# A change to a kernel

A Trainium2 kernel in Tile for eight cores. Each change is traced through the code before it is run; then its result is given, and at the end why.

## The inputs

From the reference program:

~~~python
kernel_name = 'mk_prb_d1_jaxref_r4_0bb327'
_drawn_inputs = setup_float32
def setup_float32(seed: int=0):
    np.random.seed(seed)
    _w = jnp.asarray
    def _L0_attn_setup():
        import jax, jax.numpy as jnp
        import numpy as np
        H = 16
        SEG = 512
        DIL = 8
        BLOCK_M = 64
        key = jax.random.key(0)
        k1, k2, k3 = jax.random.split(key, 3)
        B, M, D = (2, 2048, 256)
        x = jax.random.normal(k1, (B, M, D), dtype=jnp.float32)
        Wqkv = jax.random.normal(k2, (3 * D, D), dtype=jnp.float32) * 0.02
        Wout = jax.random.normal(k3, (D, D), dtype=jnp.float32) * 0.02
        return {'x': x, 'Wqkv': Wqkv, 'Wout': Wout}
    _L0_attn_in = _L0_attn_setup()
    def _L0_ffn_setup():
        import jax, jax.numpy as jnp
        import numpy as np
        HIDDEN = 256
        INTER = 1024
        key = jax.random.key(0)
        k1, k2, k3, k4, k5 = jax.random.split(key, 5)
        hidden_states = jax.random.normal(k1, (4, 512, HIDDEN), dtype=jnp.float32)
        W1 = jax.random.normal(k2, (HIDDEN, INTER), dtype=jnp.float32) * (1.0 / np.sqrt(HIDDEN))
        b1 = jax.random.normal(k3, (INTER,), dtype=jnp.float32) * 0.02
        W2 = jax.random.normal(k4, (INTER, HIDDEN), dtype=jnp.float32) * (1.0 / np.sqrt(INTER))
        b2 = jax.random.normal(k5, (HIDDEN,), dtype=jnp.float32) * 0.02
        return {'hidden_states': hidden_states, 'W1': W1, 'b1': b1, 'W2': W2, 'b2': b2}
    _L0_ffn_in = _L0_ffn_setup()
    _d = {'L0_attn_x': _L0_attn_in['x'], 'L0_attn_Wqkv': _L0_attn_in['Wqkv'], 'L0_attn_Wout': _L0_attn_in['Wout'], 'L0_ffn_W1': _L0_ffn_in['W1'], 'L0_ffn_b1': _L0_ffn_in['b1'], 'L0_ffn_W2': _L0_ffn_in['W2'], 'L0_ffn_b2': _L0_ffn_in['b2']}
    _x0 = _d['L0_attn_x']
    _d['L0_attn_x'] = jax.random.normal(jax.random.fold_in(jax.random.key(0), 1), (16, 1024, 256), dtype=_x0.dtype)
    del _x0
    return _d
def setup_float32(seed=0):
    import zlib
    import numpy as np
    out = dict(_drawn_inputs(seed))
    spreads = {}
    factors = {'L0_attn_Wqkv': 5.357, 'L0_attn_Wout': 5.332, 'L0_ffn_b1': 4.93, 'L0_ffn_b2': 3.541}
    for name, (base, spread) in spreads.items():
        noise = np.random.default_rng([zlib.crc32(name.encode()), seed]).standard_normal(out[name].shape)
        drawn = base * np.exp(spread * noise) if base else spread * noise
        out[name] = jnp.asarray(drawn.astype(out[name].dtype))
    for name, factor in factors.items():
        out[name] = (out[name] * factor).astype(out[name].dtype)
    return out
def setup_inputs():
    return {k: jnp.asarray(v).astype(jnp.bfloat16) for k, v in setup_float32(0).items()}
~~~

## The kernel

This version passes the check below.

~~~python
import numpy as np
import ml_dtypes
import concourse.bass as bass
import concourse.tile as tile
from concourse import mybir
from concourse.libnrt import ArmIdentity, get_dma_mask_from_physical
BF = mybir.dt.bfloat16
F32 = mybir.dt.float32
ACT = mybir.ActivationFunctionType
ALU = mybir.AluOpType
AX = mybir.AxisListType
NSEG = 4
NJ = 4
D = 256
INTER = 1024
PA = {ArmIdentity(k, n=128).logical: ArmIdentity(k, n=128).pa for k in range(128)}
ORDER = """
vbd:G warm:A bn_0_0:D bn_0_2:D rs_0_0:A wqt_0:P0 xn_0_0:D rs_0_2:A xn_0_1:D wqe_0:A xt_0_0:P1
xn_0_3:D xn_0_2:D bn_1_0:D xte_0_0:A xt_0_1:P2 wqt_1:P3 xte_0_1:A wqe_1:A qq_0_1:P0 b1t:P1
qq_0_0:P2 rs_1_0:G b1e:D qqe_0_1:A bn_2_0:D f1_0_7:P3 qqe_0_0:A kk_0:P1 f1_0_0:P0 kke_0:A
f1_0_2:P2 xn_1_3:G f1e_0_7:A sc_0_1_0:P0 xn_1_2:D sc_0_0_1:P1 f1e_0_0:A xn_1_0:D wot:P1
mx_0_1_0:D f1_0_6:P3 xn_1_1:G f1e_0_2:A f1_0_5:P0 f1e_0_6:A f1_0_1:P2 mx_0_0_1:D rs_2_0:G
f1e_0_5:A xt_1:P3 f1e_0_1:A vv_0:P0 sb_0_1_0:D xte_1:A xn_2_1:G f1_0_4:P2 sb_0_0_1:D vve_0:A
sc_0_0_0:P0 woe:A xn_2_3:G kk_1:P3 f1_0_3:P0 f1e_0_4:A kke_1:D sc_0_1_1:P1 mx_0_0_0:D f1e_0_3:A
xn_2_2:G qq_1_0:P1 ex_0_1_0:A f1_1_7:P3 mx_0_1_1:D f1_1_3:P2 xn_2_0:G f1e_1_7:A f1_1_2:P0
qqe_1_0:A sb_0_0_0:D f1_1_6:P3 f1e_1_2:A rd_3_0:G xt_2:P1 f1e_1_6:A rd_0_2:G bn_3_0:D f1_1_4:P0
xte_2:A kb_1:G f1_1_0:P3 rd_0_0:G sc_1_0_1:P0 f1e_1_3:A sb_0_1_1:D f1_2_0:P1 rd_2_2:G f1e_1_4:A
qq_1_1:P2 rd_0_3:G f1e_2_0:A f1_2_6:P0 mx_1_0_1:D rd_0_1:G f1e_1_0:A kk_2:P1 sc_1_0_0:P1
rs_3_0:G qqe_1_1:A f1_1_1:P3 f1e_2_6:D kke_2:A ex_0_1_1:A f1_2_4:P2 mx_1_0_0:D xk_1:G qq_2_0:P1
f1e_1_1:A f2_0_0_0:P0 xk_2:G sb_1_0_1:D qqe_2_0:A f1_2_2:P3 f1e_2_4:A rd_1_2:G f2_0_1_0:P
ex_0_0_0:A sb_1_0_0:D xn_3_0:G ad_0_1:P1 sc_1_1_1:P0 ln_0_1:A an_0_1:P2 mx_1_1_1:D xn_3_3:G
sc_1_1_0:P1 re_0_1:A vv_1:P1 f1e_2_2:A f2_0_0_1:P mx_1_1_0:D rd_1_1:G f2_0_1_1:P vve_1:A
ex_0_0_1:A rd_3_1:G f1_2_5:P3 nm_0_1:D qq_2_1:P1 kb_2:G f1e_2_5:A sb_1_1_0:D ad_0_0:P2 xn_3_1:G
qqe_2_1:A f2_0_2_0:P3 ln_0_0:A sb_1_1_1:D an_0_0:P1 xn_3_2:G re_0_0:A f1_1_5:P2 ex_1_0_0:A
nm_0_0:D sc_2_1_1:P1 sc_2_1_0:P0 rd_2_1:G f2_0_3_0:P mx_2_1_0:D f1e_1_5:A xt_3:P1 rd_3_2:G
ex_1_1_1:A op_0_0:P rd_1_3:G f1_2_3:P2 mx_2_1_1:D xte_3:A rd_3_3:G op_0_1:P op_0_2:P op_0_3:P
rd_1_0:G fi_0_0:D f2_0_2_1:P f1e_2_3:A rd_2_3:G sb_2_1_0:D kk_3:P1 ex_1_1_0:A f1_2_1:P0 rd_2_0:G
qq_3_1:P2 kke_3:A sb_2_1_1:D f2_0_3_1:P f1e_2_1:A kb_3:G f1_3_1:P1 ex_1_0_1:A xk_3:G fi_0_1:D
sc_2_0_0:P0 sc_2_0_1:P1 qqe_3_1:A ad_1_1:P0 mx_2_0_0:D ad_1_0:P3 ln_1_1:A f2_1_2_0:P2 f1e_3_1:A
f2_1_3_0:P mx_2_0_1:D ln_1_0:A f1_3_2:P0 re_1_1:A f2_1_0_0:P1 sb_2_0_0:D f1e_3_2:A qq_3_0:P3
f2_1_2_1:P sb_2_0_1:D qqe_3_0:A an_1_1:P0 re_1_0:A an_1_0:P3 ex_2_1_1:A sc_3_0_1:P0 nm_1_1:D
sc_3_1_1:P1 f2_1_1_0:P nm_1_0:D ex_2_1_0:A vv_3:P0 mx_3_1_1:D f2_1_3_1:P vve_3:A f2_1_1_1:P
ex_2_0_0:A mx_3_0_1:D vv_2:P3 op_1_0:P op_1_1:P ex_2_0_1:A op_1_3:P sb_3_1_1:D f1_2_7:P0 vve_2:A
op_1_2:P f2_1_0_1:P f1e_2_7:A fi_1_1:D ad_2_1:P3 an_2_1:P0 sb_3_0_1:D ln_2_1:A ad_2_0:P2
sc_3_1_0:P1 ln_2_0:A an_2_0:P3 fi_1_0:D re_2_0:A sc_3_0_0:P0 f2_2_2_0:P2 mx_3_1_0:D re_2_1:A
f2_2_3_0:P ex_3_0_1:A f2_2_2_1:P nm_2_1:D f2_2_3_1:P ex_3_1_1:A nm_2_0:D f1_3_6:P1 sb_3_1_0:D
op_2_2:P f1e_3_6:A op_2_3:P f1_3_0:P0 fi_2_1:D f2_2_0_0:P3 ex_3_1_0:A mx_3_0_0:D op_2_0:P
f2_2_0_1:P f1e_3_0:A f2_2_1_0:P sb_3_0_0:D f2_2_1_1:P op_2_1:P f1_3_4:P1 fi_2_0:D ex_3_0_0:A
ad_3_1:P2 f1e_3_4:D f1_3_3:P0 ln_3_1:A ad_3_0:P3 f1e_3_3:D an_3_1:P1 re_3_1:A f1_3_7:P2 ln_3_0:A
nm_3_1:D f1_3_5:P0 re_3_0:A f1e_3_7:D an_3_0:P3 f1e_3_5:A f2_3_1_0:P1 nm_3_0:D f2_3_1_1:P
op_3_1:P f2_3_2_0:P1 fi_3_1:D f2_3_2_1:P op_3_2:P f2_3_3_0:P2 fi_3_2:D f2_3_0_0:P0 f2_3_3_1:P
op_3_3:P f2_3_0_1:P fi_3_3:D op_3_0:P fi_3_0:D
"""
PE_SUB = []
WARM = 7
N_SPLIT, SPLIT = 1, 2
PO_POOLS = "spsp"
def input_shard_spec():
    return {"L0_attn_x": (("core_a", "core_b", "hbm"), None, None)}
def kernel(tc, ins, outs):
    nc = tc.nc
    x, Wqkv, Wout = ins["L0_attn_x"], ins["L0_attn_Wqkv"], ins["L0_attn_Wout"]
    W1, b1, W2, b2 = ins["L0_ffn_W1"], ins["L0_ffn_b1"], ins["L0_ffn_W2"], ins["L0_ffn_b2"]
    out = outs[0]
    xv = x.rearrange("b t d -> (b t) d").rearrange("(s j p) d -> s p j d", s=NSEG, j=NJ, p=128)
    ov = out.rearrange("b t d -> (b t) d").rearrange(
        "(r s j p) d -> s j p r d", r=8, s=NSEG, j=NJ, p=128)
    ident_d = nc.inline_tensor(np.eye(128, dtype=ml_dtypes.bfloat16), name="ident_c")
    p = np.arange(128)
    mask_np = np.stack([((p // 16) % 2 == 0), ((p // 16) % 2 == 1)], axis=1).astype(np.float32)
    mask_d = nc.inline_tensor(mask_np, name="mask_c")
    with (
        tc.sbuf_pool(name="const", bufs=1) as cp,
        tc.sbuf_pool(name="persist", bufs=1) as pp,
        tc.sbuf_pool(name="work", bufs=2) as wp,
        tc.psum_pool(name="ps_sc", bufs=1) as ps_sc,
        tc.psum_pool(name="ps_p", bufs=1) as ps_p,
    ):
        xs = [pp.tile([128, NJ, D], BF, name=f"x{s}") for s in range(NSEG)]
        ident = cp.tile([128, 128], BF, name="ident")
        mask = cp.tile([128, 2], F32, name="mask")
        wqkv_raw = cp.tile([128, 6, D], BF, name="wqkv_raw")
        wout_raw = cp.tile([128, 2, D], BF, name="wout_raw")
        w1 = cp.tile([128, 2, INTER], BF, name="w1")
        w2 = cp.tile([128, 8, D], BF, name="w2")
        b1r = cp.tile([8, 128], BF, name="b1r")
        b2b = cp.tile([128, D], BF, name="b2b")
        wqkv_v = Wqkv.rearrange("(c p) d -> p c d", p=128)
        nc.sync.dma_start(out=xs[0][:, 0:2], in_=xv[0][:, 0:2])
        nc.scalar.dma_start(out=xs[0][:, 2:4], in_=xv[0][:, 2:4])
        nc.sync.dma_start(out=wqkv_raw[:, 0:2], in_=wqkv_v[:, 0:2])
        nc.scalar.dma_start(out=ident[:], in_=ident_d[:, :])
        nc.sync.dma_start(out=wqkv_raw[:, 2:6], in_=wqkv_v[:, 2:6])
        nc.sync.dma_start(out=xs[1][:], in_=xv[1])
        nc.sync.dma_start(out=b1r[:], in_=b1.rearrange("(c p) -> c p", p=128))
        nc.sync.dma_start(out=mask[:], in_=mask_d[:, :])
        nc.sync.dma_start(out=w1[:], in_=W1.rearrange("(c p) i -> p c i", p=128))
        nc.sync.dma_start(out=xs[2][:], in_=xv[2])
        nc.sync.dma_start(out=xs[3][:], in_=xv[3])
        nc.sync.dma_start(out=wout_raw[:], in_=Wout.rearrange("(c p) d -> p c d", p=128))
        nc.sync.dma_start(out=w2[:], in_=W2.rearrange("(c p) d -> p c d", p=128))
        nc.sync.dma_start(out=b2b[:], in_=b2[:].partition_broadcast(128))
        vbd = pp.tile([128, NSEG, 8, 32], BF, name="vbd")
        wqkvT = cp.tile([128, 2, 3 * D], BF, name="wqkvT")
        woutT = cp.tile([128, 2, D], BF, name="woutT")
        b1T = cp.tile([128, 8], F32, name="b1T")
        rx = pp.tile([128, NSEG, 7, NJ, D], BF, name="rx")
        def per_seg(pool, shape, dt, name):
            return [pool.tile(shape, dt, name=f"{name}{s}") for s in range(NSEG)]
        sts = per_seg(pp, [128, NJ, 6], F32, "st")
        mvs = per_seg(pp, [128, NJ, 2], F32, "mv")
        lnvs = per_seg(pp, [128, NJ], F32, "lnv")
        rstds = per_seg(pp, [128, NJ], F32, "rstd")
        xns = per_seg(pp, [128, NJ, D], BF, "xn")
        xnTs = per_seg(pp, [128, 2, 512], BF, "xnT")
        qTs = per_seg(pp, [128, 2, 512], BF, "qT")
        kbds = per_seg(pp, [128, 2, 2, 64], BF, "kbd")
        xbs = per_seg(pp, [128, NJ, D], F32, "xb")
        hTs = per_seg(pp, [128, 8, 512], BF, "hT")
        atTs = qTs
        ofs = xns
        live = {}
        czs = [pp.tile([128, 4, 32], BF, name=f"cz{k}") for k in range(2)] if PE_SUB else []
        wz = xns[NSEG - 1][:].rearrange("p a b -> p (a b)")[:, 0:512]
        mhalf = cp.tile([128, NJ], F32, name="mhalf")
        eps_ln = cp.tile([128, 1], F32, name="eps_ln")
        eps_den = cp.tile([128, 1], F32, name="eps_den")
        onesbd = cp.tile([128, 32], BF, name="onesbd")
        ws = per_seg(pp, [128, 8, 512], BF, "w")
        sds = [pp.tile([128, 1024], BF, name=f"sd{k}") for k in range(4 if PE_SUB else 5)]
        sds.append(wqkv_raw[:].rearrange("p a b -> p (a b)")[:, 0:1024])
        free_sd = list(range(len(sds)))
        def wtile(s):
            return ws[s]
        E = mybir.EngineType
        by_letter = {"P": nc.tensor, "A": nc.scalar, "D": nc.vector, "G": nc.gpsimd}
        banks = [ps_p.tile([128, 512], F32, name=f"p{k}") for k in range(4)]
        scs = [ps_sc.tile([128, 2, 512], F32, name=f"sc{k}") for k in range(2)]
        slot = [0]
        def bank(shape, dt):
            t = banks[slot[0]][:] if dt is F32 else banks[slot[0]][:].bitcast(dt)
            t = t[:, 0:int(np.prod(shape[1:]))]
            return t if len(shape) == 2 else t.rearrange("p (a b) -> p a b", a=shape[1])
        def copy(eng, dst, src):
            (nc.scalar.copy if eng is nc.scalar else nc.vector.tensor_copy)(dst, src)
        def xk(s, dc):
            return xnTs[s][:, dc].rearrange("p (k e) -> p k e", e=8)[:, :, 0]
        def u_warm(eng):
            nc.scalar.preload_act_table_set("natural_log_exp_and_others")
        def u_vbd(eng):
            nc.gpsimd.memset(vbd[:], 0.0)
            nc.gpsimd.memset(onesbd[:], 0.0)
            nc.gpsimd.memset(onesbd[0:64, 0:16], 1.0)
            nc.gpsimd.memset(onesbd[64:128, 16:32], 1.0)
            if PE_SUB:
                for cz in czs:
                    nc.gpsimd.memset(cz[:], 0.0)
        def u_wqt(eng, part):
            e0, e1 = ((0, 2), (2, 6))[part]
            pt = live["wq", part] = bank([128, 2, (e1 - e0) * 128], BF)
            for dc in range(2):
                for ec in range(e0, e1):
                    nc.tensor.transpose(pt[:, dc, (ec - e0) * 128:(ec - e0 + 1) * 128],
                                        wqkv_raw[:, ec, dc * 128:(dc + 1) * 128], ident[:])
        def u_wqe(eng, part):
            e0, e1 = ((0, 2), (2, 6))[part]
            copy(eng, wqkvT[:, :, e0 * 128:e1 * 128], live["wq", part][:])
        def u_b1t(eng):
            live["b1"] = bank([128, 8], BF)
            nc.tensor.transpose(live["b1"][:], b1r[:], ident[0:8, 0:8])
        def u_b1e(eng):
            copy(eng, b1T[:], live["b1"][:])
        def u_wot(eng):
            pt = live["wo"] = bank([128, 2, D], BF)
            for dc in range(2):
                for ec in range(2):
                    nc.tensor.transpose(pt[:, dc, ec * 128:(ec + 1) * 128],
                                        wout_raw[:, ec, dc * 128:(dc + 1) * 128], ident[:])
        def u_woe(eng):
            copy(eng, woutT[:], live["wo"][:])
        def u_bn(eng, s, a):
            b = a + 2 if s == 0 else NJ
            for j in range(a, b):
                nc.vector.bn_stats(sts[s][:, j, :], xs[s][:, j, :])
            for j in range(a, b):
                nc.vector.bn_aggr(mvs[s][:, j, :], sts[s][:, j, :])
        def u_rs(eng, s, a):
            b = a + 2 if s == 0 else NJ
            if eng is nc.scalar:
                nc.scalar.activation(lnvs[s][:, a:b], mvs[s][:, a:b, 1], ACT.Ln, bias=eps_ln[:])
                nc.scalar.activation(rstds[s][:, a:b], lnvs[s][:, a:b], ACT.Exp, scale=-0.5)
            else:
                nc.gpsimd.tensor_scalar(lnvs[s][:, a:b], mvs[s][:, a:b, 1], 1e-5, None, ALU.add)
                nc.gpsimd.tensor_tensor(rstds[s][:, a:b], lnvs[s][:, a:b], mhalf[:, a:b], ALU.pow)
        def u_xn(eng, s, j):
            eng.tensor_scalar(xns[s][:, j, :], xs[s][:, j, :], mvs[s][:, j, 0:1],
                              rstds[s][:, j:j + 1], ALU.subtract, ALU.mult)
        def u_rd(eng, s, j):
            nc.gpsimd.tensor_tensor(xbs[s][:, j, :], xs[s][:, j, :], b2b[:], ALU.add)
        def u_xt(eng, s, h=None):
            j0, j1 = (0, NJ) if h is None else (2 * h, 2 * h + 2)
            pt = live["xt", s, h] = bank([128, 2, (j1 - j0) * 128], BF)
            for j in range(j0, j1):
                for dc in range(2):
                    nc.tensor.transpose(pt[:, dc, (j - j0) * 128:(j - j0 + 1) * 128],
                                        xns[s][:, j, dc * 128:(dc + 1) * 128], ident[:])
        def u_xte(eng, s, h=None):
            dst = xnTs[s][:] if h is None else xnTs[s][:, :, h * 256:(h + 1) * 256]
            copy(eng, dst, live["xt", s, h][:])
        def u_kk(eng, s):
            pk = live["kk", s] = bank([128, 2, 64], F32)
            for c in range(2):
                for dc in range(2):
                    nc.tensor.matmul(pk[:, c, :], wqkvT[:, dc, D + c * 128:D + (c + 1) * 128],
                                     xk(s, dc), start=(dc == 0), stop=(dc == 1))
        def u_kke(eng, s):
            pk = live["kk", s]
            if s > 0:
                kr = live["kr", s] = wp.tile([128, 2, 64], BF, name="kr")
                copy(eng, kr[:], pk[:])
                return
            for h2 in range(2):
                if eng is nc.scalar:
                    eng.activation(kbds[s][:, :, h2, :], pk[:], ACT.Copy, scale=mask[:, h2:h2 + 1])
                else:
                    eng.tensor_scalar(kbds[s][:, :, h2, :], pk[:], mask[:, h2:h2 + 1], None, ALU.mult)
        def u_kb(eng, s):
            nc.gpsimd.tensor_tensor(kbds[s][:], live["kr", s][:].unsqueeze(2).broadcast_to([128, 2, 2, 64]),
                                    mask[:].unsqueeze(1).unsqueeze(3).broadcast_to([128, 2, 2, 64]), ALU.mult)
        def u_qq(eng, s, c):
            pq = live["qq", s, c] = bank([128, 512], F32)
            for dc in range(2):
                nc.tensor.matmul(pq[:], wqkvT[:, dc, c * 128:(c + 1) * 128], xnTs[s][:, dc, :],
                                 start=(dc == 0), stop=(dc == 1))
        def u_qqe(eng, s, c):
            copy(eng, qTs[s][:, c, :], live["qq", s, c][:])
        def u_xk(eng, s):
            live["xk", s] = wp.tile([128, 2, 128], BF, name="xk")
            for h2 in range(2):
                eng.tensor_copy(live["xk", s][:, :, 64 * h2:64 * h2 + 64],
                                xnTs[s][:].rearrange("p c (k e) -> p c k e", e=8)[:, :, :, 0])
        def u_vv(eng, s):
            pv = live["vv", s] = bank([128, 8, 32], F32)
            for dc in range(2):
                if s > 0:
                    nc.tensor.matmul(pv[:].rearrange("p a b -> p (a b)"), live["xk", s][:, dc, :],
                                     wqkvT[:, dc, 2 * D:3 * D], start=(dc == 0), stop=(dc == 1))
                    continue
                for h2 in range(2):
                    nc.tensor.matmul(pv[64 * h2:64 * h2 + 64].rearrange("p a b -> p (a b)"), xk(s, dc),
                                     wqkvT[:, dc, 2 * D:3 * D], start=(dc == 0), stop=(dc == 1))
        def u_vve(eng, s):
            pv = live["vv", s]
            copy(eng, vbd[0:64, s, :, 0:16], pv[0:64, :, 0:16])
            copy(eng, vbd[64:128, s, :, 16:32], pv[64:128, :, 16:32])
        def blocks(sc):
            return sc[:].rearrange("p h (n m) -> p (h n) m", m=64)
        def u_sc(eng, s, c, h):
            sc = live["sc", s, c, h] = scs[slot[0]]
            for k in range(2):
                rows = slice(64 * h + 32 * k, 64 * h + 32 * k + 32)
                nc.tensor.matmul(sc[:, k, :], kbds[s][rows, c].rearrange("p a b -> p (a b)"),
                                 qTs[s][rows, c, :], start=True, stop=(s, c, h) not in PE_SUB)
        def u_mx(eng, s, c, h):
            if (s, c, h) in PE_SUB:
                cm = live["mx", s, c, h] = czs[PE_SUB.index((s, c, h)) % 2]
                dst = cm[:, 2 * h:2 * h + 2, 0:8]
                src = live["sc", s, c, h][:].rearrange("p h (n m) -> p h n m", m=64)
            else:
                cm = live["mx", s, c, h] = wp.tile([128, 16], F32, name="cm", bufs=4)
                dst, src = cm[:], blocks(live["sc", s, c, h])
            nc.vector.tensor_reduce(dst, src, AX.X, ALU.max)
        def u_ct(eng, s, c, h):
            pt = live["ct", s, c, h] = bank([128, 128], BF)
            nc.tensor.transpose(pt[:], live["mx", s, c, h][:].rearrange("p a b -> p (a b)"), ident[:])
        def u_cte(eng, s, c, h):
            cT = live["cT", s, c, h] = wp.tile([128, 128], BF, name="cT", bufs=2)
            rows = slice(64 * h, 64 * h + 64)
            copy(eng, cT[rows, :], live["ct", s, c, h][rows, :])
        def u_cs(eng, s, c, h):
            for k in range(2):
                rows = slice(64 * h + 32 * k, 64 * h + 32 * k + 32)
                nc.tensor.matmul(live["sc", s, c, h][:, k, :], live["cT", s, c, h][rows, :], ind[rows, :],
                                 start=False, stop=True)
        def u_sb(eng, s, c, h):
            live["sd", s, c, h] = free_sd.pop(0)
            sd = live["sb", s, c, h] = sds[live["sd", s, c, h]]
            nc.vector.tensor_tensor(sd[:, 0:1024].rearrange("p (n m) -> p n m", m=64), blocks(live["sc", s, c, h]),
                                    live["mx", s, c, h][:].unsqueeze(2).broadcast_to([128, 16, 64]),
                                    ALU.subtract)
        def u_ex(eng, s, c, h):
            g = c * 4 + 2 * h
            src = (live["sc", s, c, h][:].rearrange("p k m -> p (k m)") if (s, c, h) in PE_SUB
                   else live["sb", s, c, h][:, 0:1024])
            nc.scalar.activation(wtile(s)[:, g:g + 2, :].rearrange("p a b -> p (a b)"), src, ACT.Exp, scale=0.25)
            if (s, c, h) not in PE_SUB:
                free_sd.append(live["sd", s, c, h])
        def u_an(eng, s, c):
            pn = live["an", s, c] = bank([128, 512], F32)
            for k in range(4):
                nc.tensor.matmul(pn[32 * k:32 * k + 32, :], vbd[:, s, 4 * c + k, :], wtile(s)[:, 4 * c + k, :],
                                 start=True, stop=True)
        def u_ad(eng, s, c):
            pd = live["ad", s, c] = bank([128, 512], F32)
            for k in range(4):
                nc.tensor.matmul(pd[32 * k:32 * k + 32, :], onesbd[:], wtile(s)[:, 4 * c + k, :],
                                 start=True, stop=True)
        def u_ln(eng, s, c):
            rec = live["re", s, c] = wp.tile([128, 512], F32, name="rec", bufs=3)
            nc.scalar.activation(rec[:], live["ad", s, c][:], ACT.Ln, bias=eps_den[:])
        def u_re(eng, s, c):
            rec = live["re", s, c]
            nc.scalar.activation(rec[:], rec[:], ACT.Exp, scale=-1.0)
        def u_nm(eng, s, c):
            nc.vector.tensor_tensor(atTs[s][:, c, :], live["an", s, c][:], live["re", s, c][:], ALU.mult)
        def u_f1(eng, s, i):
            ph = live["f1", s, i] = bank([128, 512], F32)
            for dc in range(2):
                nc.tensor.matmul(ph[:], w1[:, dc, i * 128:(i + 1) * 128], xnTs[s][:, dc, :],
                                 start=(dc == 0), stop=(dc == 1))
        def u_f1e(eng, s, i):
            ph = live["f1", s, i]
            if eng is nc.scalar:
                eng.activation(hTs[s][:, i, :], ph[:], ACT.Relu, bias=b1T[:, i:i + 1])
            else:
                eng.tensor_scalar(hTs[s][:, i, :], ph[:], b1T[:, i:i + 1], 0.0, ALU.add, ALU.max)
        def alone(s, j):
            return s == NSEG - 1
        def po(s, j):
            if alone(s, j):
                return live["po", s, j]
            return live["po", s, j // 2][:, j % 2, :]
        def group(s, j, n_mm):
            key = ("grp", s, j if alone(s, j) else j // 2)
            units_left = live.get(key, 3 if alone(s, j) else 6)
            first = key not in live
            live[key] = units_left - 1
            return [(first and k == 0, units_left == 1 and k == n_mm - 1) for k in range(n_mm)]
        def u_f2(eng, s, j, half):
            if half == 0 and alone(s, j):
                live["po", s, j] = (scs[slot[0]][:, 0, 0:D] if PO_POOLS[j] == "s"
                                    else bank([128, D], F32)[:])
            elif half == 0 and j % 2 == 0:
                live["po", s, j // 2] = bank([128, 2, D], F32)
            for k, (start, stop) in enumerate(group(s, j, 4)):
                i = 4 * half + k
                nc.tensor.matmul(po(s, j), hTs[s][:, i, j * 128:(j + 1) * 128], w2[:, i, :],
                                 start=start, stop=stop)
        def u_op(eng, s, j):
            for dc, (start, stop) in enumerate(group(s, j, 2)):
                nc.tensor.matmul(po(s, j), atTs[s][:, dc, j * 128:(j + 1) * 128], woutT[:, dc, :],
                                 start=start, stop=stop)
        def u_fi(eng, s, j):
            if s == NSEG - 1:
                nc.vector.tensor_tensor(ofs[s][:, j, :], po(s, j), xbs[s][:, j, :], ALU.add)
            else:
                js = slice(j * 2, j * 2 + 2)
                nc.vector.tensor_tensor(ofs[s][:, js, :], live["po", s, j][:], xbs[s][:, js, :], ALU.add)
        units = {k[2:]: f for k, f in list(locals().items()) if k.startswith("u_")}
        done = []
        with tc.manual_schedule(engines={E.PE, E.Activation, E.DVE, E.Pool}):
            nc.vector.memset(wz, 0.0)
            nc.gpsimd.memset(mhalf[:], -0.5)
            nc.gpsimd.memset(eps_ln[:], 1e-5)
            nc.gpsimd.memset(eps_den[:], 1e-10)
            pz = scs[0]
            def keep_warm(n):
                for k in range(n):
                    nc.tensor.matmul(pz[:, k % 2, :], wz[:, 0:128], wz, start=True, stop=True)
            keep_warm(WARM)
            for unit in ORDER.split():
                name, letter = unit.split(":")
                letter, slot[0] = letter[0], int(letter[1:] or 0)
                kind, *idx = name.split("_")
                units[kind](by_letter[letter], *map(int, idx))
                if name == "xt_0_1":
                    keep_warm(1)
                if kind == "fi":
                    done.append(tuple(map(int, idx)))
        pieces = []
        for n, (s, j) in enumerate(done):
            j0, j1 = (j, j + 1) if s == NSEG - 1 else (2 * j, 2 * j + 2)
            cuts = SPLIT if n >= len(done) - N_SPLIT else 1
            for q in range(cuts):
                pieces.append((s, j0, j1, q * 128 // cuts, (q + 1) * 128 // cuts))
        with tc.collective(replica_groups=[list(range(8))], shared_outs=[rx[:]], sems=len(pieces)) as cc:
            for arm in tc.SwitchCoreId([mybir.EngineType.Pool, mybir.EngineType.SP], n=128):
                r = arm.logical % 8
                base = arm.logical - r
                me = PA[arm.logical]
                if r == 0:
                    total = 0
                    for q in range(1, 8):
                        total += bin(get_dma_mask_from_physical(PA[base + q].phys, me.phys)).count("1")
                    cc.wait_entry_barrier(synchronizes=[rx[:]])
                    for k, (s, a, b, p0, p1) in enumerate(pieces):
                        if p0 == 0:
                            for j in range(a, b):
                                nc.sync.dma_start(out=ov[s, j][:, 0], in_=ofs[s][:, j])
                        cc.wait_inc(cc.sems[k], total, acquire=[rx[p0:p1, s, :, a:b]])
                        for j in range(a, b):
                            nc.sync.dma_start(out=ov[s, j][p0:p1, 1:8], in_=rx[p0:p1, s, :, j])
                else:
                    dst = PA[base]
                    for k, (s, a, b, p0, p1) in enumerate(pieces):
                        cc.remote_dma(rx[p0:p1, s, r - 1, a:b], ofs[s][p0:p1, a:b], remote_sem=cc.sems[k],
                                      pid=dst.pnc, routing_id=dst.rid,
                                      dma_engine_mask=get_dma_mask_from_physical(me.phys, dst.phys))
~~~

## The check

Each version is built for the chip and then run in the instruction-level simulator with its race detector on. The run must end, and the outputs must be finite and agree with the reference within bounds. A version can fail by a data race, a semaphore race, a deadlock, NaN or inf, wrong values, a read of memory that it has not written, or a refusal by the build. The simulator fills memory that was never written with NaN and refuses most reads of bytes that still belong to an earlier tile. Tile gives a tile its slot at its first write; tiles of one tag take their slots in the order in which the code first writes them, while other ready work may be reordered; a deadlock over slots is found when the kernel is built.

## Change 1, to the kernel above

~~~diff
--- before.py
+++ after.py
@@ -15,41 +15,41 @@
 INTER = 1024
 PA = {ArmIdentity(k, n=128).logical: ArmIdentity(k, n=128).pa for k in range(128)}
 ORDER = """
-vbd:G warm:A bn_0_0:D bn_0_2:D rs_0_0:A wqt_0:P0 xn_0_0:D rs_0_2:A xn_0_1:D wqe_0:A xt_0_0:P1
-xn_0_3:D xn_0_2:D bn_1_0:D xte_0_0:A xt_0_1:P2 wqt_1:P3 xte_0_1:A wqe_1:A qq_0_1:P0 b1t:P1
-qq_0_0:P2 rs_1_0:G b1e:D qqe_0_1:A bn_2_0:D f1_0_7:P3 qqe_0_0:A kk_0:P1 f1_0_0:P0 kke_0:A
-f1_0_2:P2 xn_1_3:G f1e_0_7:A sc_0_1_0:P0 xn_1_2:D sc_0_0_1:P1 f1e_0_0:A xn_1_0:D wot:P1
-mx_0_1_0:D f1_0_6:P3 xn_1_1:G f1e_0_2:A f1_0_5:P0 f1e_0_6:A f1_0_1:P2 mx_0_0_1:D rs_2_0:G
-f1e_0_5:A xt_1:P3 f1e_0_1:A vv_0:P0 sb_0_1_0:D xte_1:A xn_2_1:G f1_0_4:P2 sb_0_0_1:D vve_0:A
-sc_0_0_0:P0 woe:A xn_2_3:G kk_1:P3 f1_0_3:P0 f1e_0_4:A kke_1:D sc_0_1_1:P1 mx_0_0_0:D f1e_0_3:A
-xn_2_2:G qq_1_0:P1 ex_0_1_0:A f1_1_7:P3 mx_0_1_1:D f1_1_3:P2 xn_2_0:G f1e_1_7:A f1_1_2:P0
-qqe_1_0:A sb_0_0_0:D f1_1_6:P3 f1e_1_2:A rd_3_0:G xt_2:P1 f1e_1_6:A rd_0_2:G bn_3_0:D f1_1_4:P0
-xte_2:A kb_1:G f1_1_0:P3 rd_0_0:G sc_1_0_1:P0 f1e_1_3:A sb_0_1_1:D f1_2_0:P1 rd_2_2:G f1e_1_4:A
-qq_1_1:P2 rd_0_3:G f1e_2_0:A f1_2_6:P0 mx_1_0_1:D rd_0_1:G f1e_1_0:A kk_2:P1 sc_1_0_0:P1
-rs_3_0:G qqe_1_1:A f1_1_1:P3 f1e_2_6:D kke_2:A ex_0_1_1:A f1_2_4:P2 mx_1_0_0:D xk_1:G qq_2_0:P1
-f1e_1_1:A f2_0_0_0:P0 xk_2:G sb_1_0_1:D qqe_2_0:A f1_2_2:P3 f1e_2_4:A rd_1_2:G f2_0_1_0:P
-ex_0_0_0:A sb_1_0_0:D xn_3_0:G ad_0_1:P1 sc_1_1_1:P0 ln_0_1:A an_0_1:P2 mx_1_1_1:D xn_3_3:G
-sc_1_1_0:P1 re_0_1:A vv_1:P1 f1e_2_2:A f2_0_0_1:P mx_1_1_0:D rd_1_1:G f2_0_1_1:P vve_1:A
-ex_0_0_1:A rd_3_1:G f1_2_5:P3 nm_0_1:D qq_2_1:P1 kb_2:G f1e_2_5:A sb_1_1_0:D ad_0_0:P2 xn_3_1:G
-qqe_2_1:A f2_0_2_0:P3 ln_0_0:A sb_1_1_1:D an_0_0:P1 xn_3_2:G re_0_0:A f1_1_5:P2 ex_1_0_0:A
-nm_0_0:D sc_2_1_1:P1 sc_2_1_0:P0 rd_2_1:G f2_0_3_0:P mx_2_1_0:D f1e_1_5:A xt_3:P1 rd_3_2:G
-ex_1_1_1:A op_0_0:P rd_1_3:G f1_2_3:P2 mx_2_1_1:D xte_3:A rd_3_3:G op_0_1:P op_0_2:P op_0_3:P
-rd_1_0:G fi_0_0:D f2_0_2_1:P f1e_2_3:A rd_2_3:G sb_2_1_0:D kk_3:P1 ex_1_1_0:A f1_2_1:P0 rd_2_0:G
-qq_3_1:P2 kke_3:A sb_2_1_1:D f2_0_3_1:P f1e_2_1:A kb_3:G f1_3_1:P1 ex_1_0_1:A xk_3:G fi_0_1:D
-sc_2_0_0:P0 sc_2_0_1:P1 qqe_3_1:A ad_1_1:P0 mx_2_0_0:D ad_1_0:P3 ln_1_1:A f2_1_2_0:P2 f1e_3_1:A
-f2_1_3_0:P mx_2_0_1:D ln_1_0:A f1_3_2:P0 re_1_1:A f2_1_0_0:P1 sb_2_0_0:D f1e_3_2:A qq_3_0:P3
-f2_1_2_1:P sb_2_0_1:D qqe_3_0:A an_1_1:P0 re_1_0:A an_1_0:P3 ex_2_1_1:A sc_3_0_1:P0 nm_1_1:D
-sc_3_1_1:P1 f2_1_1_0:P nm_1_0:D ex_2_1_0:A vv_3:P0 mx_3_1_1:D f2_1_3_1:P vve_3:A f2_1_1_1:P
-ex_2_0_0:A mx_3_0_1:D vv_2:P3 op_1_0:P op_1_1:P ex_2_0_1:A op_1_3:P sb_3_1_1:D f1_2_7:P0 vve_2:A
-op_1_2:P f2_1_0_1:P f1e_2_7:A fi_1_1:D ad_2_1:P3 an_2_1:P0 sb_3_0_1:D ln_2_1:A ad_2_0:P2
-sc_3_1_0:P1 ln_2_0:A an_2_0:P3 fi_1_0:D re_2_0:A sc_3_0_0:P0 f2_2_2_0:P2 mx_3_1_0:D re_2_1:A
-f2_2_3_0:P ex_3_0_1:A f2_2_2_1:P nm_2_1:D f2_2_3_1:P ex_3_1_1:A nm_2_0:D f1_3_6:P1 sb_3_1_0:D
-op_2_2:P f1e_3_6:A op_2_3:P f1_3_0:P0 fi_2_1:D f2_2_0_0:P3 ex_3_1_0:A mx_3_0_0:D op_2_0:P
-f2_2_0_1:P f1e_3_0:A f2_2_1_0:P sb_3_0_0:D f2_2_1_1:P op_2_1:P f1_3_4:P1 fi_2_0:D ex_3_0_0:A
-ad_3_1:P2 f1e_3_4:D f1_3_3:P0 ln_3_1:A ad_3_0:P3 f1e_3_3:D an_3_1:P1 re_3_1:A f1_3_7:P2 ln_3_0:A
-nm_3_1:D f1_3_5:P0 re_3_0:A f1e_3_7:D an_3_0:P3 f1e_3_5:A f2_3_1_0:P1 nm_3_0:D f2_3_1_1:P
-op_3_1:P f2_3_2_0:P1 fi_3_1:D f2_3_2_1:P op_3_2:P f2_3_3_0:P2 fi_3_2:D f2_3_0_0:P0 f2_3_3_1:P
-op_3_3:P f2_3_0_1:P fi_3_3:D op_3_0:P fi_3_0:D
+vbd:G warm:A bn_0_0:D bn_0_2:D rs_0_0:A wqt_0:P0 xn_0_1:D rs_0_2:A xn_0_0:D wqe_0:A xt_0_0:P1
+xn_0_3:D xn_0_2:D bn_1_0:D xte_0_0:A xt_0_1:P2 wqt_1:P3 xte_0_1:A b1t:P0 wqe_1:A qq_0_1:P1 b1e:D
+f1_0_7:P2 rs_1_0:G qqe_0_1:A bn_2_0:D kk_0:P0 vv_0:P3 kke_0:A f1_0_5:P1 vve_0:A f1_0_1:P0
+xn_1_2:G f1e_0_7:A xn_1_1:D sc_0_1_1:P0 f1e_0_1:A xn_1_0:D sc_0_1_0:P1 f1_0_2:P3 xn_1_3:D
+rs_2_0:G mx_0_1_1:D f1e_0_5:A xt_1:P2 f1e_0_2:A f1_0_3:P0 mx_0_1_0:D xte_1:A rd_2_2:G f1_0_0:P1
+xn_2_2:G f1_0_6:P3 f1e_0_0:A sb_0_1_1:D qq_0_0:P2 f1e_0_6:A f1_1_3:P1 xn_2_1:G f1e_0_3:A
+sb_0_1_0:D f1_1_7:P3 qqe_0_0:A f1_0_4:P0 xn_2_3:G f1e_1_7:A f1_1_1:P2 bn_3_0:D f1e_1_3:A kk_1:P3
+sc_0_0_1:P0 kke_1:A xn_2_0:G sc_0_0_0:P1 f1e_0_4:A f1_1_5:P1 f1e_1_1:A qq_1_0:P3 mx_0_0_1:D
+kb_1:G f1e_1_5:A xt_2:P0 rd_0_3:G qqe_1_0:A mx_0_0_0:D qq_1_1:P2 xte_2:A rs_3_0:G f1_1_4:P1
+f1_1_0:P3 qqe_1_1:D f1e_1_4:A qq_2_0:P0 sb_0_0_0:D rd_1_2:G f1e_1_0:A f1_2_3:P2 xn_3_3:G
+qqe_2_0:A kk_2:P1 f1_2_6:P3 sb_0_0_1:D ex_0_1_1:A f1_2_1:P0 xn_3_0:G f1e_2_3:A sc_1_0_1:P1
+kke_2:D sc_1_1_1:P0 f1e_2_6:D f1e_2_1:A f2_0_2_0:P1 xn_3_1:G mx_1_0_1:D ex_0_0_0:A f2_0_2_1:P
+qq_2_1:P2 xn_3_2:G mx_1_1_1:D ex_0_0_1:A f2_0_3_0:P f1_2_0:P3 ex_0_1_0:A rd_3_2:G sb_1_0_1:D
+xt_3:P0 rd_2_0:G f1e_2_0:A sb_1_1_1:D rd_0_2:G sc_1_0_0:P1 qqe_2_1:A ad_0_1:P3 xte_3:A xk_2:G
+ad_0_0:P2 mx_1_0_0:D sc_1_1_0:P0 rd_2_3:G ln_0_0:A qq_3_1:P0 xk_3:G ln_0_1:A mx_1_1_0:D
+f1_2_7:P2 qqe_3_1:A rd_1_3:G qq_3_0:P3 f1e_2_7:A rd_3_3:G sb_1_0_0:D f1_2_5:P0 qqe_3_0:A
+f1_3_2:P2 kb_2:G f1e_2_5:A f2_0_3_1:P sb_1_1_0:D rd_3_1:G re_0_0:A an_0_0:P3 rd_3_0:G f1e_3_2:A
+an_0_1:P0 nm_0_0:D sc_2_0_1:P1 xk_1:G re_0_1:A sc_2_0_0:P0 wot:P2 mx_2_0_1:D f2_0_0_0:P3
+rd_0_0:G woe:A f2_0_1_0:P ex_1_0_1:A rd_1_0:G nm_0_1:D vv_1:P2 rd_2_1:G f2_0_1_1:P mx_2_0_0:D
+vve_1:A f1_3_5:P0 ex_1_1_1:A rd_0_1:G op_0_0:P rd_1_1:G f2_0_0_1:P sb_2_0_1:D f1e_3_5:A op_0_1:P
+ex_1_1_0:A op_0_3:P f1_1_6:P2 fi_0_0:D f1_2_4:P0 ex_1_0_0:A sb_2_0_0:D op_0_2:P f1_1_2:P3
+f1e_1_6:A fi_0_1:D sc_2_1_1:P1 f1e_1_2:A sc_2_1_0:P0 ad_1_0:P2 mx_2_1_1:D ad_1_1:P1 f1e_2_4:A
+f1_3_4:P3 ln_1_1:A f2_1_0_0:P0 mx_2_1_0:D f1e_3_4:A kk_3:P1 f2_1_0_1:P kke_3:A ln_1_0:A
+f2_1_2_0:P3 sb_2_1_1:D kb_3:G f2_1_3_0:P re_1_0:A f2_1_2_1:P re_1_1:A sb_2_1_0:D ex_2_1_1:A
+an_1_0:P1 an_1_1:P2 nm_1_0:D sc_3_1_1:P1 sc_3_1_0:P0 ex_2_0_1:A f2_1_1_0:P nm_1_1:D vv_2:P1
+mx_3_1_0:D f2_1_1_1:P ex_2_0_0:A op_1_1:P f1_2_2:P2 ex_2_1_0:A mx_3_1_1:D op_1_0:P op_1_2:P
+f2_1_3_1:P f1e_2_2:A fi_1_0:D op_1_3:P vve_2:A ad_2_0:P2 sb_3_1_1:D ad_2_1:P1 f2_2_0_0:P0
+ln_2_1:A f2_2_1_0:P sb_3_1_0:D ln_2_0:A f2_2_1_1:P re_2_0:A an_2_0:P1 fi_1_1:D re_2_1:A
+an_2_1:P2 sc_3_0_0:P1 nm_2_0:D ex_3_1_0:A sc_3_0_1:P0 f1_3_1:P3 nm_2_1:D f2_2_0_1:P ex_3_1_1:A
+mx_3_0_1:D f2_2_2_0:P1 op_2_0:P f1e_3_1:A op_2_1:P mx_3_0_0:D ad_3_1:P2 f2_2_3_0:P ln_3_1:A
+fi_2_0:D f1_3_0:P3 re_3_1:A f1_3_6:P2 sb_3_0_1:D f1e_3_0:A op_2_3:P f2_2_2_1:P f1e_3_6:A
+sb_3_0_0:D op_2_2:P ex_3_0_1:A f2_2_3_1:P vv_3:P0 fi_2_1:D f1_3_3:P3 ex_3_0_0:A f1_3_7:P2
+vve_3:D f1e_3_3:A f1e_3_7:D ad_3_0:P1 an_3_1:P0 ln_3_0:A f2_3_1_0:P3 nm_3_1:D re_3_0:A an_3_0:P2
+f2_3_3_0:P1 nm_3_0:D f2_3_3_1:P op_3_3:P op_3_1:P fi_3_3:D f2_3_2_0:P0 f2_3_1_1:P f2_3_0_0:P1
+fi_3_1:D op_3_0:P op_3_2:P f2_3_0_1:P f2_3_2_1:P fi_3_0:D fi_3_2:D
 """
 PE_SUB = []
 WARM = 7
~~~

### Trace

1. The diff has one hunk, the `ORDER` string; every function, tile, pool and the collective stay as they are.
 - Segment 0 and 1 front part: `wqt`, `xt`, `b1t`, `qq`, `kk`, `vv_0`, `f1` units move; PSUM banks `p0`..`p3` get new occupants.
 - Scores: `sc`, `mx`, `sb`, `ex` move; buffers `sc0`, `sc1`, `sd0`..`sd4`, the `wqkv_raw` alias, tag `cm` (4 slots).
 - Key and value helpers: `kke`/`kb` (tag `kr`, 2 slots) and `xk`/`vv` (tag `xk`, 2 slots) change order.
 - Attention tail: `ad`, `ln`, `re`, `an`, `nm` move; tag `rec` (3 slots), and `atTs = qTs`.
 - Output: `f2`, `op`, `fi` move; `po` banks and `scs`, `ofs = xns`, and the list `done`.

2. Front banks. Is a bank rewritten before its evacuation is issued? `wqt_0:P0` is read by `wqe_0` before `b1t:P0`; `b1e:D` comes before `kk_0:P0`; `kke_0` before `f1_0_1:P0`; `f1e_0_1` before `f1_0_3:P0`. Bank 1: `xt_0_0`, `xte_0_0`, `qq_0_1`, `qqe_0_1`, `f1_0_5`, `f1e_0_5`, `f1_0_0`. Bank 2: `xt_0_1`, `xte_0_1`, `f1_0_7`, `f1e_0_7`, `xt_1`, `xte_1`, `qq_0_0`. Bank 3: `wqt_1`, `wqe_1`, `vv_0`, `vve_0`, `f1_0_2`, `f1e_0_2`, `f1_0_6`. Each producer's reader is written before the bank's next producer, so the access history that Tile keeps orders them.

3. Front operands. `kk_0` and `vv_0` follow `wqe_1` and both halves of `xte_0`. `vve_0` writes into `vbd`, which `vbd:G` zeroed first. `xt_1` follows `xn_1_2`, `xn_1_1`, `xn_1_0`, `xn_1_3`; `xt_2` follows `xn_2_2`, `xn_2_1`, `xn_2_3`, `xn_2_0`. `rs_1_0:G` follows `bn_1_0:D`, and `mhalf` is filled before the loop. Nothing is read unwritten here.

4. Score buffers. Does `free_sd.pop(0)` meet an empty list? Six indices exist. The segment 0 order is `sb_0_1_1`, `sb_0_1_0`, `sb_0_0_0`, `sb_0_0_1`, taking 0 to 3, then four `ex` units return them. `sb_1_0_1` takes index 4 and `sb_1_1_1` index 5, the `wqkv_raw` alias, whose last reader `wqt_1` lies far earlier. In segments 1 and 2, `ex_1_0_1` and `ex_1_1_1` precede `sb_2_0_1`, so at most four are held. For `cm`, each `mx` is followed by its `sb` with two or three open; four slots hold them.

5. Tag `kr`. `kke_1:A` writes the first, `kb_1:G` reads it, then `kke_2:D`, then `kb_2:G`, then `kke_3:A` and `kb_3:G`. At most one is open, within the two slots of `wp` (`bufs=2`).

6. Tag `rec` has `bufs=3`. `ln_0_0` and `ln_0_1` open two; `nm_0_0` and `nm_0_1` read them before `ln_1_1` and `ln_1_0` open two more. Segment 2 opens after `nm_1_0` and `nm_1_1`. `ln_3_1` comes after `nm_2_1`, and `ln_3_0` follows. The count stays at two.

7. Tag `xk`. The writer is `live["xk", s] = wp.tile([128, 2, 128], BF, name="xk")` with `wp` at `bufs=2` and no override, so two slots serve three tiles (segments 1, 2, 3; `u_vv` for `s == 0` reads `xnTs` through the helper instead). The sole reader is `u_vv`: `live["xk", s][:, dc, :]`. In the old text the order is `xk_1`, `xk_2`, `vv_1`, `xk_3`, `vv_3`, `vv_2`: the third tile is written after `vv_1` has freed the first slot. In the new text the order is `xk_2:G` (after `xte_3:A`), `xk_3:G` (after `qq_3_1:P0`), `xk_1:G` (after `sc_2_0_1:P1`), then `vv_1:P2`, later `vv_2:P1`, last `vv_3:P0`.

8. Can the third tile get a slot? First write of the segment 2 tile takes slot 0, that of segment 3 takes slot 1. The first `tensor_copy` of `xk_1` on Pool needs one of them released. Slot 0 is released after `vv_2`'s matmuls, slot 1 after `vv_3`'s. Both are on the tensor queue behind `vv_1`, because the whole loop sits in `with tc.manual_schedule(engines={E.PE, E.Activation, E.DVE, E.Pool})` and the text fixes the order for PE and Pool. `vv_1` reads the segment 1 tile, so it needs `xk_1`. The chain is `xk_1` → slot freed by `vv_2` → `vv_1` earlier on PE → `xk_1`: a cycle.

9. Is there an escape? Could Pool write `xk_1` earlier? Tiles of one tag are first written in code order, so segment 1 remains third. Could `vv_2` run ahead of `vv_1` on PE? The text places `vv_1` first, and `tc.manual_schedule` lists `E.PE`, so the tensor queue keeps that order. The cycle closes on every schedule.

10. Remaining places, briefly. Pair groups of segments 0 to 2 open with an even `j`: `f2_0_2_0` before `f2_0_3_0`, `f2_0_0_0` before `f2_0_1_0`, `f2_1_0_0` before `f2_1_1_0`, `f2_1_2_0` before `f2_1_3_0`, `f2_2_0_0` before `f2_2_1_0`, `f2_2_2_0` before `f2_2_3_0`. Segment 3 puts `j` 1 and 3 in banks 3 and 1, and 2 and 0 in `sc0` and `sc1`, after the last scores. Each `fi_3_j` follows its three units. `woe` precedes `op_0_0`, and `pieces` is rebuilt from `done`, the same for both sides of the collective.

11. Weighing. The bank, `sd`, `cm`, `kr` and `rec` reuse closes in the traced places. The certain fault is the `xk` tag: three tiles open with two slots, and the first reader in the PE order wants the tile that has no slot. The forecast is a slot deadlock, found while the kernel is built, before any value is computed.

Verdict before the run: it deadlocks (chance of passing: 3 in 100).

### Result

The version deadlocked.

~~~text
concourse.bass_interp.DeadlockException: Deadlock detected!
Tile xk_543 (needed by I-544, InstTensorCopy from kernel.py::240) is waiting for a slot of tag 'xk' (without tag= or offset=, a tile's tag is its name) of pool 'work' (bufs=2); all of that tag's slots are held by xk_484, xk_500.
If the tiles on a line above must be live at the same time, raise bufs= for their tag or give some of them another tag.
Core 0, ins I-545, InstTensorCopy from kernel.py::240 deadlocked waiting for instruction I-544, InstTensorCopy from kernel.py::240 to start in instruction I-545
Core 0, ins I-559, InstTensorTensor from kernel.py::199 deadlocked waiting for instruction I-545, InstTensorCopy from kernel.py::240 to start in instruction I-559
Core 0, ins I-566, InstTensorTensor from kernel.py::199 deadlocked waiting for instruction I-559, InstTensorTensor from kernel.py::199 to start in instruction I-566
Core 0, ins I-568, InstMatmult from kernel.py::246 deadlocked waiting for instruction I-544, InstTensorCopy from kernel.py::240 to complete in instruction I-568
Core 0, ins I-568, InstMatmult from kernel.py::246 deadlocked waiting for instruction I-545, InstTensorCopy from kernel.py::240 to complete in instruction I-568
Core 0, ins I-569, InstMatmult from kernel.py::246 deadlocked waiting for instruction I-568, InstMatmult from kernel.py::246 to start in instruction I-569
Core 0, ins I-570, InstTensorTensor from kernel.py::199 deadlocked waiting for instruction I-566, InstTensorTensor from kernel.py::199 to start in instruction I-570
Core 0, ins I-571, InstMatmult from kernel.py::347 deadlocked waiting for instruction I-569, Inst
~~~

## Trying a fix

Step 8 found it: `xk_543` is the segment 1 tile, `xk_484` and `xk_500` those of segments 2 and 3; I-568 at line 246 is `vv_1` waiting for I-544 and I-545. Moving `xk_1` forward and `xk_3` behind `vv_1` suits two slots without another 512 bytes.

~~~diff
--- before.py
+++ after.py
@@ -30,8 +30,8 @@
 qq_2_1:P2 xn_3_2:G mx_1_1_1:D ex_0_0_1:A f2_0_3_0:P f1_2_0:P3 ex_0_1_0:A rd_3_2:G sb_1_0_1:D
 xt_3:P0 rd_2_0:G f1e_2_0:A sb_1_1_1:D rd_0_2:G sc_1_0_0:P1 qqe_2_1:A ad_0_1:P3 xte_3:A xk_2:G
-ad_0_0:P2 mx_1_0_0:D sc_1_1_0:P0 rd_2_3:G ln_0_0:A qq_3_1:P0 xk_3:G ln_0_1:A mx_1_1_0:D
+ad_0_0:P2 mx_1_0_0:D sc_1_1_0:P0 rd_2_3:G ln_0_0:A qq_3_1:P0 xk_1:G ln_0_1:A mx_1_1_0:D
 f1_2_7:P2 qqe_3_1:A rd_1_3:G qq_3_0:P3 f1e_2_7:A rd_3_3:G sb_1_0_0:D f1_2_5:P0 qqe_3_0:A
 f1_3_2:P2 kb_2:G f1e_2_5:A f2_0_3_1:P sb_1_1_0:D rd_3_1:G re_0_0:A an_0_0:P3 rd_3_0:G f1e_3_2:A
-an_0_1:P0 nm_0_0:D sc_2_0_1:P1 xk_1:G re_0_1:A sc_2_0_0:P0 wot:P2 mx_2_0_1:D f2_0_0_0:P3
+an_0_1:P0 nm_0_0:D sc_2_0_1:P1 re_0_1:A sc_2_0_0:P0 wot:P2 mx_2_0_1:D f2_0_0_0:P3
 rd_0_0:G woe:A f2_0_1_0:P ex_1_0_1:A rd_1_0:G nm_0_1:D vv_1:P2 rd_2_1:G f2_0_1_1:P mx_2_0_0:D
 vve_1:A f1_3_5:P0 ex_1_1_1:A rd_0_1:G op_0_0:P rd_1_1:G f2_0_0_1:P sb_2_0_1:D f1e_3_5:A op_0_1:P
@@ -39,5 +39,5 @@
 f1e_1_6:A fi_0_1:D sc_2_1_1:P1 f1e_1_2:A sc_2_1_0:P0 ad_1_0:P2 mx_2_1_1:D ad_1_1:P1 f1e_2_4:A
 f1_3_4:P3 ln_1_1:A f2_1_0_0:P0 mx_2_1_0:D f1e_3_4:A kk_3:P1 f2_1_0_1:P kke_3:A ln_1_0:A
-f2_1_2_0:P3 sb_2_1_1:D kb_3:G f2_1_3_0:P re_1_0:A f2_1_2_1:P re_1_1:A sb_2_1_0:D ex_2_1_1:A
+f2_1_2_0:P3 sb_2_1_1:D kb_3:G xk_3:G f2_1_3_0:P re_1_0:A f2_1_2_1:P re_1_1:A sb_2_1_0:D ex_2_1_1:A
 an_1_0:P1 an_1_1:P2 nm_1_0:D sc_3_1_1:P1 sc_3_1_0:P0 ex_2_0_1:A f2_1_1_0:P nm_1_1:D vv_2:P1
 mx_3_1_0:D f2_1_1_1:P ex_2_0_0:A op_1_1:P f1_2_2:P2 ex_2_1_0:A mx_3_1_1:D op_1_0:P op_1_2:P
~~~

`xk_2` and `xk_1` take the two slots, and `vv_1` frees one before `xk_3` is written. Even a wait for `vv_2` would close no cycle, since `xk_3` is now the last Pool unit of `ORDER` and `vv_3` follows `vv_2`. Pool and PE keep every operand before its reader, and no space is added. The banks, `sd`, `kr`, `cm` and `rec`, recounted, show no second fault; one hidden in the untested tail is the remaining risk. Chance of passing: 94 in 100.

The patched version passed the check.

The patched version passed the simulator check; it was not run on a chip. The patch cures the slot cycle and keeps the rest of the new order. It gives up the early place of `xk_3`, which now stands last on Pool. A third `xk` slot would also serve, paid for by cutting `rec` from three slots to the two that step 6 counts, but no run tested that. None of the three edits was tested alone.

## Why change 1 failed

The deciding rule is in the message: a tile waits for a slot while all slots of its tag are held. That the wait never ends follows from the code, because both releasing readers stand behind the third tile's own reader on the tensor engine. Before the change the order `xk_1`, `xk_2`, `vv_1`, `xk_3` protected the same `u_xk` and its two slots.

On a chip. The build stops while the instructions are being ordered, so no program exists and nothing reaches a chip.

The trace in hindsight. The forecast was right, by the real cause. Steps 7 and 8 decided it, with step 9 closing the escapes. The printed part of the message confirms the tile without a slot, the two holders and the wait of `vv_1` for the copies of `xk_1`; that `vv_2` and `vv_3` stand behind `vv_1` is read from the code.

Step 4 is false in one count: "with two or three open". Recounted over the new `ORDER`, at most two `cm` tiles are ever open, for example `mx_0_1_1` and `mx_0_1_0` before `sb_0_1_1`. Its conclusion, that four slots hold them, stands. Step 1 is loose as well: it lists `wqt` among the units that move, but `wqt_0:P0` and `wqt_1:P3` keep their places and banks in both orders; nothing rests on that.

The failing build stopped before the rest of the new order could be tested. The patched version moves only `xk_1` and `xk_3` and passed, so the rest of the new order hid no second fault that the check finds.

To carry over. When a manually scheduled order is permuted, list for each shared tag the order of first writes against the order of last reads, each with its engine. For every tile whose first write finds all slots of its tag held, check that some slot is released by a reader that does not itself wait, through any engine's order or data, for that first write. Here both releasing readers stood behind the third tile's own reader.
